# A change to a kernel

A Trainium2 kernel in raw Bass. Each change is traced through the code before it is run; then its result is given, and at the end why.

## The inputs

From the reference program:

~~~python
kernel_name = 'mk_adaln_d1_jaxref_r4_b2f533'
~~~

The reference program's inputs, by name, type and shape:

~~~text
L0_attn_x: float32 [8, 512, 256]
L0_attn_Wq: float32 [256, 256]
L0_attn_bq: float32 [256]
L0_attn_Wk: float32 [256, 256]
L0_attn_bk: float32 [256]
L0_attn_Wv: float32 [256, 256]
L0_attn_bv: float32 [256]
L0_attn_Wo: float32 [256, 256]
L0_attn_bo: float32 [256]
L0_attn_token_positions: int32 [512]
L0_ffn_switch_w: float32 [256, 8]
L0_ffn_switch_b: float32 [8]
L0_ffn_w1: float32 [8, 256, 1024]
L0_ffn_b1: float32 [8, 1024]
L0_ffn_w2: float32 [8, 1024, 256]
L0_ffn_b2: float32 [8, 256]
L0_c: float32 [8, 256]
L0_wmod: float32 [256, 1536]
~~~

## The kernel

This version passes the check below. Parts that the changes do not touch are left out, as marked.

~~~python
import concourse.bass as bass
from concourse import mybir
from contextlib import ExitStack, nullcontext
from math import prod
F32 = mybir.dt.float32
F16 = mybir.dt.float16
BF16 = mybir.dt.bfloat16
I32 = mybir.dt.int32
ALU = mybir.AluOpType
ACT = mybir.ActivationFunctionType
AX = mybir.AxisListType
B, S, D = 8, 512, 256
H = 16
DK = D // H
P = 128
QT = S // P
NT = B * QT
KC = D // P
# ... lines 19 to 21 left out
HG = 4
G = H // HG
NU = B * G
HW = 64
# ... lines 26 to 30 left out
LEAD = 5
# ... lines 32 to 36 left out
LAG = 7
# ... lines 38 to 52 left out
EXP_UPTO = [1 + max(i for i, s in enumerate(EXP_SHOTS) if s[0] == kb) for kb in range(QT)]
P_AT = [HG * sum(S - P * k for k in range(kb)) for kb in range(QT + 1)]
def ge(eng, sem, count):
    if isinstance(count, int) and count <= 0:
        return
    eng.wait_ge(sem, count)
def build(nc, x, wq, bq, wk, bk, wv, bv, wo, bo, switch_w, switch_b, w1, b1, w2, b2, c, wmod,
          rope_cos, rope_sin, out):
    with ExitStack() as whole:
        sems = {}
        def sem(name):
            if name not in sems:
# ... lines 65 to 71 stand in the diff
        ident = sb("ident", [P, P])
        sw_b = sb("sw_b", [P, E])
        w_dram = nc.dram_tensor("w_dram", [E, P, 2, 2 * KC * F], F16, kind="Internal").ap()
        attention_part(nc, sem, x, wq, bq, wk, bk, wv, bv, wo, bo, c, wmod, rope_cos, rope_sin, switch_w, switch_b,
                       w1, w2, row_dram, mods_dram, w_dram, logits, ident, sw_b)
        routed_part(nc, sem, ident, sw_b, logits, b1, b2, row_dram, w_dram, out)
def attention_part(nc, sem, x, wq, bq, wk, bk, wv, bv, wo, bo, c, wmod, rope_cos, rope_sin, switch_w, switch_b,
                   w1, w2, row_dram, mods_dram, w_dram, logits, ident, sw_b):
    with ExitStack() as ctx:
        def sb(name, shape, dt=F32):
            return ctx.enter_context(nc.sbuf_tensor(name, shape, dt))
        def bank(name):
            return ctx.enter_context(nc.psum_tensor(name, [P, 512], F32))
        def bank_pair(name):
            return ctx.enter_context(nc.psum_tensor(name, [P, 2, 512], F32))
        xs = sb("xs", [P, 2, QT, D])
# ... lines 88 to 94 stand in the diff
        row_eps = sb("row_eps", [P, 2])
        row_rstd = sb("row_rstd", [P, 2])
        h_tr = sb("h_tr", [P, QT, KC, P])
# ... lines 98 to 104 left out
        h_t = sb("h_t", [P, KC, P])
# ... lines 106 to 113 left out
        prob = sb("prob", [P, 2, P_AT[QT]])
# ... lines 115 to 118 left out
        att_t = sb("att_t", [P, QT, KC, P])
        raw = sb("raw", [P, 2, PIECE])
        halves = sb("halves", [P, 2, 2 * PIECE], F16)
        gated = sb("gated", [P, D])
        w_qkv = sb("w_qkv", [P, KC, 3 * D])
# ... lines 124 to 130 stand in the diff
        ps_a, ps_b = bank("ps_a"), bank("ps_b")
        ps_max, ps_sc = bank_pair("ps_max"), bank_pair("ps_sc")
        ps_pv, ps_nd = bank("ps_pv"), bank("ps_nd")
        nat = prob[:, 0, 0:3 * KC * D].rearrange("p (w c i) -> p w c i", w=3, c=KC)
        nat_o = prob[:, 1, 0:KC * D].rearrange("p (c i) -> p c i", c=KC)
        wmod_sb = prob[:, 0, 1536:1536 + KC * 6 * D].rearrange("p (c n) -> p c n", c=KC)
        c_sb = prob[0:B, 1, 512:512 + D]
# ... lines 138 to 147 stand in the diff
        rows_v = row_dram[:, 0:2 * D].rearrange("(b t p) d -> b p t d", t=QT, p=P)
        def piece_raw(m):
            e, c = m // 8, m % 8
# ... lines 151 to 162 left out
            return both[:, :, 0, :], both[:, :, 1, :], both, stored[:, 2 * (c - 4):2 * (c - 3), :, :]
        raw_loaded, w_scaled, w_hi, w_lo, w_stored = ([sem(f"{n}{m}") for m in range(2)] for n in
# ... lines 165 to 170 stand in the diff
        row_stats, row_mv_done, row_var, row_rs = sem("row_stats"), sem("row_mv_done"), sem("row_var"), sem("row_rs")
        hat_done, scaled_done, h_done = sem("hat_done"), sem("scaled_done"), sem("h_done")
        htr_ps, htr_kept = sem("htr_ps"), sem("htr_kept")
        logit_ps, logit_t_kept, logit_tp, logits_kept = (sem("logit_ps"), sem("logit_t_kept"), sem("logit_tp"),
                                                         sem("logits_kept"))
        w_loaded, wo_loaded, mod_loaded, c_loaded = sem("w_loaded"), sem("wo_loaded"), sem("mod_loaded"), sem("c_loaded")
        bias_loaded, rope_loaded = sem("bias_loaded"), sem("rope_loaded")
        bias_spread = sem("bias_spread")
        idents_done, consts_done = sem("idents_done"), sem("consts_done")
        wt_ps, wt_kept, c_exp_done, silu_done = sem("wt_ps"), sem("wt_kept"), sem("c_exp_done"), sem("silu_done")
        ct_ps, ct_kept, mod_ps, mod_kept = sem("ct_ps"), sem("ct_kept"), sem("mod_ps"), sem("mod_kept")
        gates_ps, gates_done, gates_saved = sem("gates_ps"), sem("gates_done"), sem("gates_saved")
# ... lines 183 to 198 left out
        o_ps, gated_done, x1_done = sem("o_ps"), sem("gated_done"), sem("x1_done")
        block = ctx.enter_context(nc.Block())
        def place(n):
            return (n // QT) % 2, n % QT
        def lead_banks(T):
            return (ps_b[:, :], ps_a[:, :]) if T % 2 == (LEAD - 1) % 2 else (ps_sc[:, 1, :], ps_sc[:, 0, :])
        tail_banks = (ps_a, ps_b, ps_sc[:, 0, :], ps_sc[:, 1, :])
        @block.sync
# ... lines 207 to 214 stand in the diff
            sp.dma_start(wmod_sb[:, :, 0:2 * D], wmod_v[:, :, 0:2 * D]).then_inc(mod_loaded, 16)
            sp.dma_start(cos_t[:, :, :], rope_cos.rearrange("(t p) d -> p t d", p=P)).then_inc(rope_loaded, 16)
# ... lines 217 to 222 stand in the diff
            sp.wait_ge(bias_split, 3)
            for n in range(3):
                sp.dma_start(bias3[n:n + 1, :].rearrange("a (r e) -> a r e", e=64), bias_parts[:, n, :]).then_inc(bias_spread, 16)
            sp.dma_start(xs[:, 1, :, :], x_v[1]).then_inc(xs_loaded[1], 16)
# ... lines 227 to 233 stand in the diff
            def store_rows(b):
                sp.wait_ge(x1_done, QT * (b + 1))
                sp.wait_ge(h_done, QT * (b + 1))
                sp.dma_start(rows_v[b], rows[:, b % 2, :, :]).then_inc(rows_stored[b % 2], 16)
            def load_xr(b):
                sp.wait_ge(rows_stored[b % 2], 16 * (b // 2))
                sp.dma_start(rows[:, b % 2, :, D:2 * D], x_v[b]).then_inc(xr_loaded[b % 2], 16)
            def spread_gate(b):
                sp.dma_start(row_dram[b * S:(b + 1) * S, AT_GATE:AT_GATE + D],
                             mods_dram[0, b, :].partition_broadcast(S)).then_inc(gate_rows_saved, 16)
            def load_piece(m):
                ge(sp, w_lo[m % 2], m // 2)
# ... lines 246 to 256 left out
            sp.wait_ge(gates_done, 1)
            sp.dma_start(mods_dram.rearrange("g b d -> b g d"), mod_r).then_inc(gates_saved, 16)
# ... lines 259 to 261 left out
            for U in range(NU):
                for m in (2 * U, 2 * U + 1):
                    if m + 2 < 2 * NU:
                        load_piece(m + 2)
                    store_piece(m)
                if U % 4 == 1 and U // 4 + 3 < B:
# ... lines 268 to 275 left out
            for b in range(NU // 4 - 2, B):
                store_rows(b)
            for half in range(2):
                sp.wait_ge(rows_stored[half], 16 * (B // 2))
                sp.wait_ge(w_stored[half], 16 * NU)
            sp.wait_ge(gate_rows_saved, 16 * B)
        @block.gpsimd
        def _(pool):
# ... lines 284 to 290 left out
            nc.gpsimd.memset(ones3[:, :], 1.0).then_inc(consts_done, 1)
# ... lines 292 to 303 left out
            def rotate(T):
                par, t = place(T)
                pool.wait_ge(rope_done, 3 * T + 3)
                ge(pool, hi_done, 2 * T)
                ge(pool, lo_done, 2 * T)
                nc.gpsimd.tensor_tensor(rot[:, :], rot_a[:, :], rot_b[:, :], ALU.add).then_inc(rot_done, 1)
                q_v = q_aug[:, par, t, :].rearrange("p (h w) -> p h w", w=HW)
                nc.gpsimd.memset(q_v[:, :, 3 * DK:3 * DK + 1], 0.0).then_inc(row_cleared, 1)
            def clear_future(U, kb):
                pool.wait_ge(exp_done, NSHOT * U + EXP_UPTO[kb])
                diag = prob[:, U % 2, P_AT[kb]:P_AT[kb + 1]].rearrange("p (h q) -> p h q", h=HG)[:, :, 0:P]
# ... lines 315 to 320 left out
            def row_hat(Y):
                par, t = place(Y)
                at = Y % 2
                if t == 0:
                    ge(pool, rows_stored[par], 16 * (Y // (2 * QT)))
                pool.wait_ge(row_rs, Y + 1)
                nc.gpsimd.tensor_scalar(rows[:, par, t, 0:D], rows[:, par, t, D:2 * D], row_mv[:, at, 0:1], row_rstd[:, at:at + 1],
                                        ALU.subtract, ALU.mult).then_inc(hat_done, 1)
            def row_modulate(Y):
                par, t = place(Y)
                if t == 0:
                    pool.wait_ge(mods_loaded[par], 16 * (Y // (2 * QT) + 1))
                h = rows[:, par, t, 0:D]
                pool.wait_ge(hat_done, Y + 1)
# ... lines 335 to 340 stand in the diff
                nc.gpsimd.tensor_tensor(lo, piece_raw(m)[0], hi, ALU.subtract).then_inc(w_lo[m % 2], 1)
            rstd_of(0)
# ... lines 343 to 363 left out
            for T in range(LEAD):
                rotate(T)
                if T + 2 <= LEAD:
# ... lines 367 to 372 stand in the diff
                if T + 1 < NT:
                    rstd_of(T + 1)
                clear_future(U, 1)
# ... lines 376 to 381 stand in the diff
                    row_hat(U - QT - 1)
                    row_modulate(U - QT - 1)
# ... lines 384 to 393 left out
        def _(pe):
            mm = nc.tensor.matmul
            pe.wait_ge(idents_done, 4)
            for _ in range(WARM):
                mm(ps_nd[:, 0:P], ident16[:, :], ident16[:, :], start=True, stop=True)
# ... lines 399 to 404 left out
            def modulation(first_part, ps):
                for n in range(2 * KC):
                    at = first_part * D + n * P
                    for k in range(KC):
# ... lines 409 to 414 stand in the diff
                              start=(n == 0 and k == 0), stop=(k == KC - 1), skip_group_check=True)
                return last
            pe.wait_ge(silu_done, 1)
            for k in range(KC):
                last = nc.tensor.transpose(ps_b[:, k * B:(k + 1) * B], c_silu[:, k * P:(k + 1) * P], ident[0:B, 0:B])
            last.then_inc(ct_ps, 1)
            pe.wait_ge(w_loaded, 48)
            for n, ps in enumerate((ps_sc[:, 0, :], ps_sc[:, 1, :], ps_max[:, 0, :])):
                weight_transposes(nat[:, n, :, :], ps)
            def x_transposes(T, ps, divided=0):
                pe.wait_ge(xhat_done, T + 1)
                ge(pe, att_done, divided)
# ... lines 427 to 429 left out
            def project_qk(T, k, ps, kept_before):
                if k == 0:
                    pe.wait_ge(ht_done, KC * T + KC)
                    ge(pe, qt_kept, kept_before)
                    mm(ps, ones3[:, :], bias3[:, 0:2 * D], start=True, stop=False)
                last = mm(ps, h_t[:, k, :], w_qkv[:, k, 0:2 * D], start=False, stop=(k == KC - 1))
                if k == KC - 1:
# ... lines 437 to 445 stand in the diff
                pe.wait_ge(hi_done, 2 * T + 2)
                pe.wait_ge(lo_done, 2 * T + 2)
# ... lines 448 to 458 left out
            def max_scores(V, s):
                par, g = place(V)
                qt, first, n = MAX_SHOTS[s]
                L = P * (qt + 1)
                if s == 0 and g == 0:
                    pe.wait_ge(qt_kept, V + QT)
                    pe.wait_ge(kt_kept, V + QT)
                ge(pe, max_done, NSHOT * V + s)
                for m in range(n):
                    pair = 2 * g + first + m
                    for j in range(2):
                        rows = slice(HW * j, HW * (j + 1))
                        mm(ps_max[:, j, m * L:(m + 1) * L], q_t[rows, par, pair, qt * P:(qt + 1) * P],
                           k_t[rows, par, pair, 0:L], start=(m == 0), stop=False, skip_group_check=True)
                for side in range(2):
                    for j in range(2):
                        rows = slice(HW * j, HW * (j + 1))
                        at = L - P + HW * side
                        o = ps_max[:, j, 0:n * L].rearrange("p (m l) -> p m l", m=n)[:, :, at:at + HW]
                        last = mm(o, tri_w[rows, side, :], tri[rows, 0:n, :], start=False, stop=(side == 1),
                                  skip_group_check=True)
                last.then_inc(max_ps, 1)
            def shift_rows(V):
                par, g = place(V)
                pe.wait_ge(negmax_done, V + 1)
                ge(pe, exp_done, NSHOT * V)
# ... lines 485 to 490 left out
            def scores(U, s):
                par, g = place(U)
# ... lines 493 to 498 left out
                for m in range(n):
                    pair = 2 * g + first + m
                    for j in range(2):
                        rows = slice(HW * j, HW * (j + 1))
                        last = mm(ps_sc[:, j, m * L:(m + 1) * L], k_t[rows, par, pair, kb * P:(kb + 1) * P],
                                  q_t[rows, par, pair, kb * P:S], start=(m == 0), stop=(m == n - 1),
                                  skip_group_check=True)
                last.then_inc(sc_ps, 1)
            def weigh(U, kb):
                par, g = place(U)
                pe.wait_ge(masked, QT * U + kb + 1)
                L = S - P * kb
                p_kb = prob[:, U % 2, P_AT[kb]:P_AT[kb + 1]].rearrange("p (j m q) -> p j m q", j=2, m=2)
                for m in range(2):
                    for j in range(2):
                        col = 2 * m + j
                        last = mm(ps_pv[32 * col:32 * col + 32, kb * P:S], v_sb[:, par, kb, HG * g + col, :],
                                  p_kb[:, j, m, :], start=(kb == 0), stop=(kb == QT - 1), skip_group_check=True)
                if kb == 0:
                    last.then_inc(pv0_ps, 1)
                if kb == QT - 1:
                    last.then_inc(pv_ps, 1)
            def tokens_first(W):
                pe.wait_ge(u_kept, W + 1)
                ge(pe, att_done, W)
                ge(pe, x1_done, W - QT + 1)
                for qt in range(QT):
                    last = nc.tensor.transpose(ps_nd[:, qt * P:(qt + 1) * P], u_sb[:, W % 2, qt * P:(qt + 1) * P], ident[:, :])
                last.then_inc(den_ps, 1)
            def att_transposes(X, ps):
                par, t = place(X)
                for k in range(KC):
                    last = nc.tensor.transpose(ps[:, k * P:(k + 1) * P], att[:, par, t, k * P:(k + 1) * P], ident[:, :])
                last.then_inc(att_tp, 1)
# ... lines 533 to 541 stand in the diff
                pe.wait_ge(h_done, Z + 1)
                for k in range(KC):
                    last = nc.tensor.transpose(ps[:, k * P:(k + 1) * P], rows[:, par, t, k * P:(k + 1) * P], ident[:, :])
                last.then_inc(htr_ps, 1)
            def logit_products(b, ps):
                pe.wait_ge(htr_kept, QT * (b + 1))
                for k in range(KC):
                    for t in range(QT):
                        last = mm(ps[32 * t:32 * t + 32, 2 * P:3 * P], sw[:, k, :], h_tr[:, t, k, :],
                                  start=(k == 0), stop=(k == KC - 1), skip_group_check=True)
                last.then_inc(logit_ps, 1)
            def logit_transposes(b, ps):
                pe.wait_ge(logit_t_kept, b + 1)
                nc.tensor.transpose(ps[:, 3 * P:4 * P], logit_t[:, :], ident[:, :]).then_inc(logit_tp, 1)
# ... lines 556 to 558 left out
            modulation(0, ps_nd)
# ... lines 560 to 562 left out
            pe.wait_ge(wt_kept, 3)
            for T in range(LEAD):
# ... lines 565 to 567 left out
                project_v(T, ps_v, T - 1)
                if T + 1 < LEAD:
                    x_transposes(T + 1, ps_pv)
# ... lines 571 to 576 stand in the diff
                    k_transposes(T - 1, ps_v)
            q_transposes(LEAD - 1, ps_b[:, :])
# ... lines 579 to 584 stand in the diff
                    pe.wait_ge(mod_rest_loaded, 16)
                    raw_part(ps_pv, 0, 4)
                if s == 1:
                    raw_part(ps_pv, 1, 3).then_inc(mods_ps, 1)
                if s == 2:
                    pe.wait_ge(ht_done, KC * LEAD + KC)
                    raw_part(ps_nd, 0, 5)
                if s == 3:
                    raw_part(ps_nd, 1, 2).then_inc(gates_ps, 1)
            shift_rows(0)
            for U in range(NU):
                T, V, X, Z = U + LEAD, U + 1, U - QT, U - LAG
                for s in range(NSHOT):
                    if V < NU:
# ... lines 599 to 618 stand in the diff
                        if T < NT:
                            project_v(T, ps_a[:, :], T)
                    if s == 3:
                        if U == 0:
                            pe.wait_ge(mods_kept, 1)
                        weigh(U, 0)
                    if s == 4:
                        if X >= 0:
                            pe.wait_ge(att_done, U)
                            ge(pe, x1_done, X)
                            att_transposes(X, ps_nd)
                        weigh(U, 1)
                    if s == 5:
                        if X >= 0:
                            project_out(X, ps_nd)
                        if T < NT:
                            q_transposes(T, ps_b[:, :])
                        if V < NU:
# ... lines 637 to 647 stand in the diff
            h_transposes(NT - LAG, ps_max[:, 1, :])
            pe.wait_ge(exp_done, NSHOT * NU)
            pe.wait_ge(att_done, NU)
            for X in range(NT - QT, NT):
                att_transposes(X, tail_banks[X % QT])
            h_transposes(NT - LAG + 1, ps_max[:, 0, :])
            for X in range(NT - QT, NT):
                project_out(X, tail_banks[X % QT])
            pe.wait_ge(htr_kept, NT - LAG + 1)
            h_transposes(NT - QT - 1, ps_max[:, 1, :])
            logit_products(B - 2, ps_max[:, 1, :])
            logit_transposes(B - 2, ps_max[:, 1, :])
            for X in range(NT - QT, NT):
                pe.wait_ge(htr_kept, X - 1)
                ge(pe, logits_kept, B - 1 if X % 2 else 0)
                h_transposes(X, ps_max[:, X % 2, :])
            logit_products(B - 1, ps_max[:, 0, :])
            logit_transposes(B - 1, ps_max[:, 0, :])
        @block.scalar
        def _(act):
            act.wait_ge(c_loaded, 16)
            nc.scalar.activation(c_exp, c_sb, ACT.Exp, scale=-1.0).then_inc(c_exp_done, 1)
            for n, ps in enumerate((ps_sc[:, 0, :], ps_sc[:, 1, :], ps_max[:, 0, :])):
                act.wait_ge(wt_ps, n + 1)
                nc.scalar.activation(w_qkv[:, :, n * D:(n + 1) * D], ps.rearrange("p (i o) -> p i o", i=KC),
                                     ACT.Copy).then_inc(wt_kept, 1)
            def keep_v(T, ps, after_unit=None):
                par, t = place(T)
# ... lines 676 to 680 left out
            def hi_parts(T):
                par, t = place(T)
# ... lines 683 to 687 left out
                for w, v in ((0, q_v), (1, k_v)):
                    nc.scalar.activation(v, r[:, w, :, None, :].to_broadcast([P, H, 2, DK]), ACT.Copy).then_inc(hi_done, 1)
            def keep_kt(T, ps):
                par, t = place(T)
                act.wait_ge(aug_ps, 2 * T + 2)
                nc.scalar.activation(k_t[:, par, :, t * P:(t + 1) * P],
                                     ps.bitcast(F16).rearrange("p (m q) -> p m q", q=P), ACT.Copy).then_inc(kt_kept, 1)
            def keep_att(X, ps):
                act.wait_ge(att_tp, X + 1)
                nc.scalar.activation(att_t[:, X % QT, :, :].rearrange("p k m -> p (k m)"), ps[:, 0:KC * P], ACT.Copy).then_inc(att_kept, 1)
            def keep_h(Z, ps):
                act.wait_ge(htr_ps, Z + 1)
                nc.scalar.activation(h_tr[:, Z % QT, :, :].rearrange("p k m -> p (k m)"), ps[:, 0:KC * P], ACT.Copy).then_inc(htr_kept, 1)
            def keep_logit_t(b, ps):
                act.wait_ge(logit_ps, b + 1)
                nc.scalar.activation(logit_t[:, :], ps[:, 2 * P:3 * P], ACT.Copy).then_inc(logit_t_kept, 1)
            def keep_logits(b, ps):
                act.wait_ge(logit_tp, b + 1)
                nc.scalar.activation(logits[:, QT * b:QT * (b + 1), :],
                                     ps[:, 3 * P:4 * P].rearrange("p (t e) -> p t e", t=QT)[:, :, 0:E], ACT.Copy).then_inc(logits_kept, 1)
            def keep_shift(V):
                par, g = place(V)
                for m in range(2):
                    act.wait_ge(shift_ps, 2 * V + 1 + m)
                    nc.scalar.activation(q_t[:, par, 2 * g + m, :], ps_sc[:, m, :].bitcast(F16)[:, 0:S], ACT.Copy).then_inc(shift_kept, 1)
            def exps(U, s):
# ... lines 714 to 716 left out
                p_kb = prob[:, U % 2, P_AT[kb]:P_AT[kb + 1]].rearrange("p (j mq) -> p j mq", j=2)
                nc.scalar.activation(p_kb[:, :, first * L:(first + n) * L], ps_sc[:, :, 0:n * L], ACT.Exp,
                                     scale=SCALE).then_inc(exp_done, 1)
            def high_piece(m):
                act.wait_ge(raw_loaded[m % 2], 16 * (m // 2) + 16)
                ge(act, w_stored[m % 2], 16 * (m // 2))
# ... lines 723 to 729 left out
            for T in range(LEAD):
                keep_v(T, lead_banks(T)[1])
                if T == 0:
                    act.wait_ge(wt_ps, 4)
                    nc.scalar.activation(w_o[:, :, :], ps_max[:, 1, :].rearrange("p (i o) -> p i o", i=KC), ACT.Copy).then_inc(wt_kept, 1)
                if T:
                    keep_kt(T - 1, lead_banks(T - 1)[1])
                hi_parts(T)
            keep_kt(LEAD - 1, ps_a[:, :])
            keep_shift(0)
            for U in range(NU):
                T, V, X, Z = U + LEAD, U + 1, U - QT, U - LAG
                if U == 1:
                    act.wait_ge(gates_saved, 16)
# ... lines 744 to 756 stand in the diff
                    if s == 2:
                        high_piece(2 * U)
                    if s == 4 and X >= 0:
                        keep_att(X, ps_nd)
# ... lines 761 to 768 stand in the diff
                keep_att(X, tail_banks[X % QT])
            keep_h(NT - LAG + 1, ps_max[:, 0, :])
            keep_h(NT - QT - 1, ps_max[:, 1, :])
            keep_logit_t(B - 2, ps_max[:, 1, :])
            keep_logits(B - 2, ps_max[:, 1, :])
            for X in range(NT - QT, NT):
                keep_h(X, ps_max[:, X % 2, :])
            keep_logit_t(B - 1, ps_max[:, 0, :])
            keep_logits(B - 1, ps_max[:, 0, :])
        @block.vector
        def _(dve):
            done = [0]
            def link(ins):
                done[0] += 1
                ins.then_inc(setup_chain, 1)
                dve.wait_ge(setup_chain, done[0])
            one_plus = mod_s[:, 0, :]
            dve.wait_ge(c_exp_done, 1)
# ... lines 787 to 793 stand in the diff
                    dve.wait_ge(bias_split, n + 1)
                    link(nc.vector.tensor_tensor(bias_f[:, :], bias_f[:, :], bias_parts[:, n, :], ALU.subtract))
            def keep_modulation(ps):
                dve.wait_ge(mod_ps, 1)
                nc.vector.tensor_copy(mod_t[:, 0:KC, :], ps[:, 0:KC * B].rearrange("p (n b) -> p n b", b=B)).then_inc(mod_kept, 1)
                nc.vector.tensor_scalar(mod_t[:, KC:2 * KC, :], ps[:, KC * B:2 * KC * B].rearrange("p (n b) -> p n b", b=B),
                                        1.0, None, ALU.add).then_inc(mod_kept, 1)
            def keep_gates():
                dve.wait_ge(gates_ps, 1)
                g = mod_r[:, 0:2, :]
                nc.vector.tensor_copy(g, ps_nd[0:B, :].rearrange("p (g d) -> p g d", g=2)).then_inc(gates_kept, 1)
                dve.wait_ge(gates_kept, 1)
                link(nc.vector.tensor_scalar(mod_s, g, 0.0, 2.0, ALU.is_ge, ALU.mult))
# ... lines 807 to 814 stand in the diff
                nc.vector.tensor_copy(mod_r[:, 3, :], ps_pv[0:B, D:2 * D]).then_inc(mods_kept, 1)
            def statistics(T):
                par, t = place(T)
# ... lines 818 to 823 left out
                nc.vector.tensor_scalar(var_eps[:, :], mean_var[:, 1:2], LN_EPS, None, ALU.add).then_inc(var_done, 1)
            def normalise(T):
                par, t = place(T)
                dve.wait_ge(rstd_done, T + 1)
                nc.vector.tensor_scalar(xhat[:, :], xs[:, par, t, :], mean_var[:, 0:1], rstd[:, :],
                                        ALU.subtract, ALU.mult).then_inc(xhat_done, 1)
            def modulate(T, ps):
                b = T // QT
                dve.wait_ge(xt_ps, T + 1)
                for k in range(KC):
                    nc.vector.tensor_scalar(h_t[:, k, :], ps[:, k * P:(k + 1) * P],
                                            mod_t[:, KC + k, b:b + 1], mod_t[:, k, b:b + 1],
                                            ALU.mult, ALU.add).then_inc(ht_done, 1)
            def rope(T, ps):
# ... lines 838 to 840 left out
                nc.vector.tensor_tensor(rot_a[:, :].rearrange("p (h d) -> p h d", d=DK), qk,
                                        cos_t[:, t, None, :].to_broadcast([P, 2 * H, DK]), ALU.mult).then_inc(rope_done, 1)
# ... lines 843 to 845 left out
                for e in range(2):
                    nc.vector.tensor_tensor(b2[:, :, :, e], qk2[:, :, :, 1 - e],
                                            s2[:, None, :, e].to_broadcast([P, 2 * H, DK // 2]), ALU.mult).then_inc(rope_done, 1)
            def lo_parts(T):
                par, t = place(T)
# ... lines 851 to 856 left out
            def keep_qt(T, ps):
                par, t = place(T)
# ... lines 859 to 861 left out
            def maxima(V, s):
                qt, first, n = MAX_SHOTS[s]
                L = P * (qt + 1)
                dve.wait_ge(max_ps, NSHOT * V + s + 1)
                dst = row_max[:, V % 2, qt, :].rearrange("p (m j) -> p j m", j=2)[:, :, first:first + n]
                nc.vector.tensor_reduce(dst, ps_max[:, :, 0:n * L].rearrange("p j (m l) -> p j m l", m=n),
                                        AX.X, ALU.max).then_inc(max_done, 1)
            def negated(V):
                par, g = place(V)
                dve.wait_ge(max_done, NSHOT * V + NSHOT)
                q_v = q_aug[:, par, :, :].rearrange("p t (h w) -> p t h w", w=HW)
                nc.vector.tensor_scalar(q_v[:, :, HG * g:HG * (g + 1), 3 * DK], row_max[:, V % 2, :, :],
                                        -1.0, None, ALU.mult).then_inc(negmax_done, 1)
            def divide(W):
                par, g = place(W)
                dve.wait_ge(den_ps, W + 1)
                sums = ps_nd[:, :].rearrange("p (t c d) -> p t c d", t=QT, c=HG)
                nc.vector.reciprocal(recip[:, :, :], sums[:, :, :, DK]).then_inc(recip_done, 1)
                dve.wait_ge(recip_done, W + 1)
                nc.vector.tensor_tensor(att[:, par, :, HG * DK * g:HG * DK * (g + 1)].rearrange("p t (c d) -> p t c d", c=HG),
                                        sums[:, :, :, 0:DK], recip[:, :, :, None].to_broadcast([P, QT, HG, DK]),
                                        ALU.mult).then_inc(att_done, 1)
            def residual(X, ps):
                par, t = place(X)
# ... lines 886 to 891 stand in the diff
                x1 = rows[:, par, t, D:2 * D]
                nc.vector.tensor_tensor(x1, x1, gated[:, :], ALU.add).then_inc(x1_done, 1)
            def row_statistics(Y):
                par, t = place(Y)
                at = Y % 2
                dve.wait_ge(x1_done, Y + 1)
                nc.vector.bn_stats(row_bn[:, :], rows[:, par, t, D:2 * D]).then_inc(row_stats, 1)
                dve.wait_ge(row_stats, Y + 1)
                ge(dve, hat_done, Y - 1)
                nc.vector.bn_aggr(row_mv[:, at, :], row_bn[:, :]).then_inc(row_mv_done, 1)
                dve.wait_ge(row_mv_done, Y + 1)
                nc.vector.tensor_scalar(row_eps[:, at:at + 1], row_mv[:, at, 1:2], LN_EPS, None, ALU.add).then_inc(row_var, 1)
            statistics(0)
            dve.wait_ge(ct_ps, 1)
            nc.vector.tensor_copy(c_t, ps_b[:, 0:KC * B].rearrange("p (c b) -> p c b", c=KC)).then_inc(ct_kept, 1)
            normalise(0)
            keep_modulation(ps_nd)
# ... lines 909 to 913 left out
            for T in range(LEAD):
                rope(T, lead_banks(T)[0])
                if T + 1 < LEAD:
                    modulate(T + 1, ps_pv)
                if T + 2 <= LEAD:
                    statistics(T + 2)
                if T:
# ... lines 921 to 926 stand in the diff
            for s in range(NSHOT):
                maxima(0, s)
# ... lines 929 to 932 left out
            for U in range(NU):
                T, V, X = U + LEAD, U + 1, U - QT
                for s in range(NSHOT):
                    if V < NU:
                        maxima(V, s)
                    if s == 0 and X > 0:
                        residual(X - 1, ps_nd)
# ... lines 940 to 950 left out
                if V < NU:
                    negated(V)
# ... lines 953 to 956 left out
                if T + 1 < NT:
                    modulate(T + 1, ps_nd)
            def row_hat(Y):
                par, t = place(Y)
                at = Y % 2
                dve.wait_ge(row_rs, Y + 1)
                if t == 0:
                    ge(dve, rows_stored[par], 16 * (Y // (2 * QT)))
                nc.vector.tensor_scalar(rows[:, par, t, 0:D], rows[:, par, t, D:2 * D], row_mv[:, at, 0:1], row_rstd[:, at:at + 1],
                                        ALU.subtract, ALU.mult).then_inc(hat_done, 1)
            def row_modulate(Y):
                par, t = place(Y)
                h = rows[:, par, t, 0:D]
                dve.wait_ge(hat_done, Y + 1)
                nc.vector.tensor_tensor(h, h, mod_rows[:, par, 1, :], ALU.mult).then_inc(scaled_done, 1)
                dve.wait_ge(scaled_done, Y + 1)
                nc.vector.tensor_tensor(h, h, mod_rows[:, par, 2, :], ALU.add).then_inc(h_done, 1)
            first = NT - QT
            residual(first - 1, ps_nd)
            row_statistics(first - 1)
            divide(NU - 1)
# ... lines 978 to 987 left out
def routed_part(nc, sem, ident, sw_b, logits, b1, b2, row_dram, w_dram, out):
    with ExitStack() as ctx:
        def sb(name, shape, dt=F32):
            return ctx.enter_context(nc.sbuf_tensor(name, shape, dt))
# ... lines 992 to 1066 left out
        def _(sp):
# ... lines 1068 to 1070 left out
            sp.dma_start(b2_rows[:, :, :].rearrange("p e d -> p (e d)"), b2.rearrange("e d -> (e d)").partition_broadcast(P)).then_inc(b2_in, 16)
# ... lines 1072 to 1118 left out
        def _(pe):
            mm = nc.tensor.matmul
            for _ in range(WARM_EARLY):
                mm(ps_h[0][0][:, 0:P], ident[:, :], ident[:, :], start=True, stop=True)
# ... lines 1123 to 1126 left out
            mm(ps_rank[:, 0:NT * E], ahead[:, :], onehot.rearrange("p t e -> p (t e)"), start=True, stop=True)
            for T in range(NT):
                done = mm(ps_rank[:, (T + 1) * E:(NT + 1) * E].rearrange("p (t e) -> p t e", e=E), ones[:, :],
                          onehot[:, T, None, :].to_broadcast([P, NT - T, E]), start=False, stop=True, skip_group_check=True)
# ... lines 1131 to 1212 left out
        def _(act):
# ... lines 1214 to 1218 left out
            for n in range(NB_FIRST):
                nc.scalar.activation(slots[:, n, :], ones[:, 0:1].to_broadcast([P, ROW]), ACT.Copy, scale=0.0).then_inc(slots_clear, 1)
# ... lines 1221 to 1253 left out
        def _(dve):
            done = [0]
            def link(ins):
                done[0] += 1
                ins.then_inc(chain, 1)
                dve.wait_ge(chain, done[0])
# ... lines 1260 to 1268 left out
            tt(onehot, iota_e, first[:, :, None].to_broadcast([P, NT, E]), ALU.is_equal).then_inc(onehot_done, 1)
# ... lines 1270 to 1293 left out
            nc.vector.scalar_tensor_tensor(out=slot_row, in0=slot_tile, scalar=-float(P), in1=slot_f,
                                           op0=ALU.mult, op1=ALU.add).then_inc(in_tile_done, 1)
            tt(parts[:, :, 0, :], in_tile[:, :, :], tile_no[:, :, None].to_broadcast([P, NT, NSLOT_T]), ALU.mult).then_inc(tile_part_done, 1)
            dve.wait_ge(in_tile_done, 1)
            for n in range(4):
                sl = slice(n * NT // 4, (n + 1) * NT // 4)
                tt(in_row[:, sl, :], slot_row[:, sl, None].to_broadcast([P, NT // 4, P]),
                   iota_r[:, None, :].to_broadcast([P, NT // 4, P]), ALU.is_equal).then_inc(in_row_done, 1)
# ... lines 1302 to 1306 left out
            ts(token[:, :], token_f, -float(P), None, ALU.add).then_inc(slots_found, 1)
# ... lines 1308 to 1311 left out
            ts(need_e[:, :], expert_f, float(E - 1), 1.0, ALU.min, ALU.add).then_inc(experts_found, 1)
            def p_quarter(n):
                sl = slice(n * NT // 4, (n + 1) * NT // 4)
                for a in range(3):
                    tt(p_parts[:, sl, a, :], in_tile[:, sl, :], p_half[:, a, sl, None].to_broadcast([P, NT // 4, NSLOT_T]),
                       ALU.mult).then_inc(p_parts_done, 1)
# ... lines 1318 to 1343 left out
            def keep_y(j):
# ... lines 1345 to 1347 left out
                nc.vector.tensor_tensor(y[:, j % 2, :], ps_y[j % 2][:, D:2 * D], row, ALU.add).then_inc(summed, 1)
                dve.wait_ge(summed, 2 * j + 1)
                nc.vector.tensor_tensor(y[:, j % 2, :], y[:, j % 2, :], ps_y[j % 2][:, 0:D], ALU.add).then_inc(summed, 1)
                dve.wait_ge(summed, 2 * j + 2)
                nc.vector.scalar_tensor_tensor(out=y[:, j % 2, :], in0=y[:, j % 2, :], scalar=slot_p[:, j:j + 1],
                                               in1=slots[:, j % NB, AT_GATE:AT_GATE + D], op0=ALU.mult, op1=ALU.mult).then_inc(gated, 1)
                dve.wait_ge(gated, j + 1)
                nc.vector.tensor_tensor(y[:, j % 2, :], y[:, j % 2, :], slots[:, j % NB, AT_X1:AT_X1 + D],
                                        ALU.add).then_inc(y_kept, 1)
# ... lines 1357 to 1396 left out
~~~

## The check

Each version is built for the chip and then run in the instruction-level simulator with its race detector on. The run must end, and the outputs must be finite and agree with the reference within bounds. A version can fail by a data race, a semaphore race, a deadlock, NaN or inf, wrong values, a read of memory that it has not written, or a refusal by the build. The simulator fills memory that was never written with NaN and refuses most reads of bytes that still belong to an earlier tile.

## Change 1, to the kernel above

~~~diff
--- before.py
+++ after.py
@@ -65,7 +65,7 @@
                 sems[name] = whole.enter_context(nc.semaphore(name))
             return sems[name]
         row_dram = nc.dram_tensor("row_dram", [B * S, ROW], F32, kind="Internal").ap()
-        mods_dram = nc.dram_tensor("mods_dram", [4, B, D], F32, kind="Internal").ap()
+        mods_dram = nc.dram_tensor("mods_dram", [5, B, D], F32, kind="Internal").ap()
         def sb(name, shape, dt=F32):
             return whole.enter_context(nc.sbuf_tensor(name, shape, dt))
         logits = sb("logits", [P, NT, E])
@@ -88,7 +88,9 @@
         rows = sb("rows", [P, 2, QT, 2 * D])
         ident16 = sb("ident16", [P, P], F16)
         mod_t = sb("mod_t", [P, 2 * KC, B])
-        mod_rows = sb("mod_rows", [P, 2, 3, D])
+        mod_rows = sb("mod_rows", [P, 2, 4, D])
+        bv_t = sb("bv_t", [P, KC])
+        bv_all = sb("bv_all", [P, KC, B])
         bn = sb("bn", [P, 6])
         row_bn = sb("row_bn", [P, 6])
         row_mv = sb("row_mv", [P, 2, 2])
@@ -124,7 +126,7 @@
         w_o = sb("w_o", [P, KC, D])
         cos_t = sb("cos_t", [P, QT, DK])
         sin_t = sb("sin_t", [P, QT, DK])
-        bias3 = sb("bias3", [3, 4 * D], BF16)
+        bias3 = sb("bias3", [3, 2 * D], BF16)
         ones3 = sb("ones3", [3, P], BF16)
         tri_w = sb("tri_w", [P, 2, P], BF16)
         tri = sb("tri", [P, 2, HW], BF16)
@@ -138,10 +140,11 @@
         c_exp = prob[0:B, 1, 768:768 + D]
         c_silu = prob[0:B, 1, 1024:1024 + D]
         c_t = prob[:, 1, 1280:1280 + KC * B].rearrange("p (c b) -> p c b", c=KC)
-        mod_r = prob[0:B, 1, 1536:1536 + 4 * D].rearrange("p (g d) -> p g d", g=4)
-        mod_s = prob[0:B, 1, 2560:2560 + 2 * D].rearrange("p (g d) -> p g d", g=2)
-        mod_m = prob[0:B, 1, 3072:3072 + 2 * D].rearrange("p (g d) -> p g d", g=2)
-        BR = 4 * D // 64
+        mod_r = prob[0:B, 1, 1536:1536 + 5 * D].rearrange("p (g d) -> p g d", g=5)
+        mod_s = prob[0:B, 1, 2816:2816 + 2 * D].rearrange("p (g d) -> p g d", g=2)
+        mod_m = prob[0:B, 1, 3328:3328 + 2 * D].rearrange("p (g d) -> p g d", g=2)
+        bo_rows = prob[0:B, 1, 3840:3840 + D]
+        BR = 2 * D // 64
         bias_f = sb("bias_f", [BR, 64])
         bias_parts = sb("bias_parts", [BR, 3, 64], BF16)
         x_v = x.rearrange("b (t p) d -> b p t d", p=P)
@@ -165,6 +168,8 @@
                                                       ("raw_loaded", "w_scaled", "w_hi", "w_lo", "w_stored"))
         xs_loaded = [sem("xs_loaded0"), sem("xs_loaded1")]
         xr_loaded = [sem("xr_loaded0"), sem("xr_loaded1")]
+        const_loaded, bv_spread, const_ps, const_added, const_kept = (sem("const_loaded"), sem("bv_spread"), sem("const_ps"),
+                                                                     sem("const_added"), sem("const_kept"))
         mods_loaded = [sem("mods_loaded0"), sem("mods_loaded1")]
         rows_stored = [sem("rows_stored0"), sem("rows_stored1")]
         sw_loaded, sw_b_loaded, sw_cleared = sem("sw_loaded"), sem("sw_b_loaded"), sem("sw_cleared")
@@ -207,8 +212,8 @@
         def _(sp):
             sp.dma_start(c_sb, c).then_inc(c_loaded, 16)
             sp.dma_start(xs[:, 0, :, :], x_v[0]).then_inc(xs_loaded[0], 16)
-            for n, b_ in enumerate((bq, bk, bv, bo)):
-                sp.dma_start(bias_f[n * BR // 4:(n + 1) * BR // 4, :], b_.rearrange("(a n) -> a n", n=64)).then_inc(bias_loaded, 16)
+            for n, b_ in enumerate((bq, bk)):
+                sp.dma_start(bias_f[n * BR // 2:(n + 1) * BR // 2, :], b_.rearrange("(a n) -> a n", n=64)).then_inc(bias_loaded, 16)
             for n, w in enumerate((wq, wk, wv)):
                 sp.dma_start(nat[:, n, :, :], w.rearrange("(c p) i -> p c i", p=P)).then_inc(w_loaded, 16)
             wmod_v = wmod.rearrange("(c p) n -> p c n", p=P)
@@ -217,6 +222,8 @@
             sp.dma_start(sin_t[:, :, :], rope_sin.rearrange("(t p) d -> p t d", p=P)).then_inc(rope_loaded, 16)
             sp.dma_start(nat_o, wo.rearrange("(c p) i -> p c i", p=P)).then_inc(wo_loaded, 16)
             sp.dma_start(wmod_sb[:, :, 2 * D:6 * D], wmod_v[:, :, 2 * D:6 * D]).then_inc(mod_rest_loaded, 16)
+            sp.dma_start(bv_t[:, :], bv.rearrange("(c p) -> p c", p=P), allow_slow_non_contiguous=True).then_inc(const_loaded, 16)
+            sp.dma_start(bo_rows, bo.partition_broadcast(B)).then_inc(const_loaded, 16)
             sp.wait_ge(sw_cleared, 1)
             sp.dma_start(sw[:, :, 0:E], switch_w.rearrange("(c p) e -> p c e", p=P)).then_inc(sw_loaded, 16)
             sp.dma_start(sw_b[:, :], switch_b.partition_broadcast(P)).then_inc(sw_b_loaded, 16)
@@ -227,7 +234,7 @@
             for b in range(2):
                 sp.dma_start(rows[:, b, :, D:2 * D], x_v[b]).then_inc(xr_loaded[b], 16)
             def load_mods(b):
-                sp.dma_start(mod_rows[:, b % 2, :, :], mods_dram[1:4, b, :].partition_broadcast(P)).then_inc(mods_loaded[b % 2], 16)
+                sp.dma_start(mod_rows[:, b % 2, :, :], mods_dram[1:5, b, :].partition_broadcast(P)).then_inc(mods_loaded[b % 2], 16)
             def load_xs(b):
                 sp.wait_ge(xhat_done, QT * (b - 1))
                 sp.dma_start(xs[:, b % 2, :, :], x_v[b]).then_inc(xs_loaded[b % 2], 16)
@@ -335,6 +342,13 @@
                 nc.gpsimd.tensor_tensor(h, h, mod_rows[:, par, 1, :], ALU.mult).then_inc(scaled_done, 1)
                 pool.wait_ge(scaled_done, Y + 1)
                 nc.gpsimd.tensor_tensor(h, h, mod_rows[:, par, 2, :], ALU.add).then_inc(h_done, 1)
+            def add_const(X):
+                par, t = place(X)
+                if t == 0:
+                    pool.wait_ge(xr_loaded[par], 16 * (X // (2 * QT) + 1))
+                    pool.wait_ge(mods_loaded[par], 16 * (X // (2 * QT) + 1))
+                x_row = rows[:, par, t, D:2 * D]
+                nc.gpsimd.tensor_tensor(x_row, x_row, mod_rows[:, par, 3, :], ALU.add).then_inc(const_added, 1)
             def low_piece(m):
                 pool.wait_ge(w_scaled[m % 2], m // 2 + 1)
                 hi, lo, _, _ = piece_halves(m)
@@ -367,6 +381,8 @@
                     rstd_of(T + 2)
             for U in range(NU):
                 T = U + LEAD
+                if U >= QT - 1:
+                    add_const(U - QT + 1)
                 clear_future(U, 0)
                 if T < NT:
                     rotate(T)
@@ -376,6 +392,9 @@
                 low_piece(2 * U)
                 clear_future(U, 2)
                 clear_future(U, 3)
+                if U == NU - 1:
+                    for X in range(NT - QT + 1, NT):
+                        add_const(X)
                 low_piece(2 * U + 1)
                 if U >= QT + 1:
                     row_power(U - QT - 1)
@@ -409,6 +428,12 @@
                         last = mm(ps[:, n * B:(n + 1) * B], wmod_sb[:, k, at:at + P], c_t[:, k, :],
                                   start=(n == 0 and k == 0), stop=(k == KC - 1), skip_group_check=True)
                 last.then_inc(mod_ps, 1)
+            def constant_row(ps):
+                pe.wait_ge(wt_kept, 4)
+                pe.wait_ge(bv_spread, 1)
+                for k in range(KC):
+                    last = mm(ps[0:B, 0:D], bv_all[:, k, :], w_o[:, k, :], start=(k == 0), stop=(k == KC - 1))
+                last.then_inc(const_ps, 1)
             def raw_part(ps, n, part):
                 for k in range(KC):
                     last = mm(ps[0:B, n * D:(n + 1) * D], c_t[:, k, :], wmod_sb[:, k, part * D:(part + 1) * D],
@@ -437,9 +462,8 @@
                     last.then_inc(qk_ps, 1)
             def project_v(T, ps, kept_before):
                 ge(pe, kt_kept, kept_before)
-                mm(ps[:, 0:D], ones3[:, :], bias3[:, 2 * D:3 * D], start=True, stop=False)
                 for k in range(KC):
-                    last = mm(ps[:, 0:D], h_t[:, k, :], w_qkv[:, k, 2 * D:3 * D], start=False, stop=(k == KC - 1))
+                    last = mm(ps[:, 0:D], h_t[:, k, :], w_qkv[:, k, 2 * D:3 * D], start=(k == 0), stop=(k == KC - 1))
                 last.then_inc(v_ps, 1)
             def q_transposes(T, ps):
                 par, t = place(T)
@@ -533,9 +557,8 @@
             def project_out(X, ps):
                 pe.wait_ge(att_kept, X + 1)
                 o = ps[:, KC * P:KC * P + D]
-                mm(o, ones3[:, :], bias3[:, 3 * D:4 * D], start=True, stop=False, skip_group_check=True)
                 for k in range(KC):
-                    last = mm(o, att_t[:, X % QT, k, :], w_o[:, k, :], start=False, stop=(k == KC - 1), skip_group_check=True)
+                    last = mm(o, att_t[:, X % QT, k, :], w_o[:, k, :], start=(k == 0), stop=(k == KC - 1), skip_group_check=True)
                 last.then_inc(o_ps, 1)
             def h_transposes(Z, ps):
                 par, t = place(Z)
@@ -571,6 +594,8 @@
                 if T == 0:
                     pe.wait_ge(wo_loaded, 16)
                     weight_transposes(nat_o, ps_max[:, 1, :])
+                if T == 2:
+                    constant_row(ps_max[:, 1, :])
                 if T:
                     ps_q, ps_v = lead_banks(T - 1)
                     q_transposes(T - 1, ps_q)
@@ -579,6 +604,7 @@
             k_transposes(LEAD - 1, ps_a[:, :])
             x_transposes(LEAD, ps_nd)
             pe.wait_ge(consts_done, 24)
+            pe.wait_ge(const_kept, 1)
             for s in range(NSHOT):
                 max_scores(0, s)
                 if s == 0:
@@ -599,20 +625,20 @@
                         max_scores(V, s)
                     scores(U, s)
                     if s == 0 and U:
+                        weigh(U - 1, 2)
                         weigh(U - 1, 3)
+                    if s == 1 and Z > 0 and Z % QT == 0:
+                        pe.wait_ge(gated_done, X)
+                        logit_products(Z // QT - 1, ps_nd)
                     if s < KC and T < NT:
                         project_qk(T, s, ps_b[:, :], T)
-                    if s == 0 and Z >= 0:
+                    if s == 1 and Z >= 0:
+                        if Z > 0 and Z % QT == 0:
+                            logit_transposes(Z // QT - 1, ps_nd)
                         pe.wait_ge(gated_done, X)
                         h_transposes(Z, ps_nd)
-                    if s == 1 and Z >= 0:
-                        pe.wait_ge(htr_kept, Z + 1)
-                        if Z % QT == QT - 1:
-                            logit_products(Z // QT, ps_nd)
-                        if Z % QT == 0 and Z:
-                            logit_transposes(Z // QT - 1, ps_nd)
                     if s == 2:
-                        ge(pe, logit_t_kept, (Z + 1) // QT)
+                        ge(pe, htr_kept, Z + 1)
                         ge(pe, logits_kept, Z // QT)
                         if U:
                             tokens_first(U - 1)
@@ -637,11 +663,11 @@
                             shift_rows(V)
                         if T < NT:
                             k_transposes(T, ps_a[:, :])
-                        weigh(U, 2)
                         if T + 1 < NT:
                             if U == 0:
                                 pe.wait_ge(gates_kept, 1)
                             x_transposes(T + 1, ps_nd, U)
+            weigh(NU - 1, 2)
             weigh(NU - 1, 3)
             tokens_first(NU - 1)
             pe.wait_ge(max_done, NSHOT * NU)
@@ -744,13 +770,14 @@
                 for s in range(NSHOT):
                     exps(U, s)
                     if s == 0 and U:
+                        if U - 1 + LEAD < NT:
+                            keep_kt(U - 1 + LEAD, ps_a[:, :])
                         keep_u(U - 1)
-                    if s == 0 and Z >= 0:
+                    if s == 1 and Z > 0 and Z % QT == 0:
+                        keep_logit_t(Z // QT - 1, ps_nd)
+                        keep_logits(Z // QT - 1, ps_nd)
+                    if s == 1 and Z >= 0:
                         keep_h(Z, ps_nd)
-                    if s == 1 and Z >= 0 and Z % QT == QT - 1:
-                        keep_logit_t(Z // QT, ps_nd)
-                    if s == 1 and Z > 0 and Z % QT == 0:
-                        keep_logits(Z // QT - 1, ps_nd)
                     if s == 3 and T < NT:
                         keep_v(T, ps_a[:, :], U if U % G == G - 1 else None)
                         hi_parts(T)
@@ -761,8 +788,6 @@
                 high_piece(2 * U + 1)
                 if V < NU:
                     keep_shift(V)
-                if T < NT:
-                    keep_kt(T, ps_a[:, :])
             keep_u(NU - 1)
             keep_h(NT - LAG, ps_max[:, 1, :])
             for X in range(NT - QT, NT):
@@ -787,7 +812,7 @@
             link(nc.vector.tensor_scalar(c_exp, c_exp, 1.0, None, ALU.add))
             link(nc.vector.reciprocal(one_plus, c_exp))
             nc.vector.tensor_tensor(c_silu, c_sb, one_plus, ALU.mult).then_inc(silu_done, 1)
-            dve.wait_ge(bias_loaded, 64)
+            dve.wait_ge(bias_loaded, 32)
             for n in range(3):
                 nc.vector.tensor_copy(bias_parts[:, n, :], bias_f[:, :]).then_inc(bias_split, 1)
                 if n < 2:
@@ -807,8 +832,8 @@
                 link(nc.vector.tensor_scalar(mod_m, g, -1.0, None, ALU.mult))
                 link(nc.vector.tensor_tensor(mod_m, mod_m, g, ALU.max))
                 link(nc.vector.tensor_scalar(mod_m, mod_m, ADA_MIN, None, ALU.max))
-                nc.vector.scalar_tensor_tensor(out=g, in0=mod_s, scalar=-1.0, in1=mod_m, op0=ALU.add,
-                                               op1=ALU.mult).then_inc(gates_done, 1)
+                link(nc.vector.scalar_tensor_tensor(out=g, in0=mod_s, scalar=-1.0, in1=mod_m, op0=ALU.add, op1=ALU.mult))
+                nc.vector.tensor_tensor(mod_r[:, 4, :], mod_r[:, 4, :], mod_r[:, 1, :], ALU.mult).then_inc(gates_done, 1)
             def keep_mods():
                 dve.wait_ge(mods_ps, 1)
                 link(nc.vector.tensor_scalar(mod_r[:, 2, :], ps_pv[0:B, 0:D], 1.0, None, ALU.add))
@@ -886,6 +911,7 @@
                 if t == 0:
                     dve.wait_ge(xr_loaded[par], 16 * (X // (2 * QT) + 1))
                     dve.wait_ge(mods_loaded[par], 16 * (X // (2 * QT) + 1))
+                dve.wait_ge(const_added, X + 1)
                 dve.wait_ge(o_ps, X + 1)
                 nc.vector.tensor_tensor(gated[:, :], ps[:, KC * P:KC * P + D], mod_rows[:, par, 0, :], ALU.mult).then_inc(gated_done, 1)
                 dve.wait_ge(gated_done, X + 1)
@@ -921,6 +947,13 @@
                     keep_qt(T - 1, lead_banks(T - 1)[0])
                 if T + 2 <= LEAD:
                     normalise(T + 2)
+                if T == 1:
+                    dve.wait_ge(const_loaded, 32)
+                    nc.vector.tensor_copy(bv_all[:, :, :], bv_t[:, :, None].to_broadcast([P, KC, B])).then_inc(bv_spread, 1)
+                if T == 3:
+                    dve.wait_ge(const_ps, 1)
+                    nc.vector.tensor_tensor(mod_r[:, 4, :], ps_max[0:B, 1, 0:D], bo_rows, ALU.add).then_inc(const_kept, 1)
+                    dve.wait_ge(const_kept, 1)
                 lo_parts(T)
             keep_qt(LEAD - 1, ps_b[:, :])
             modulate(LEAD, ps_nd)
~~~

### Trace

1. The hunks in order:
- `mods_dram` grows to 5 groups, `mod_rows` to 4. `bv_t` and `bv_all` are new.
- `bias3` shrinks to 2*D columns and BR to 8. `mod_r` gets 5 groups; `mod_s` and `mod_m` move; `bo_rows` is new in `prob` half 1.
- New semaphores: `const_loaded`, `bv_spread`, `const_ps`, `const_added`, `const_kept`.
- Sync loads only bq and bk into `bias_f`, adds two loads for bv and bo, and `load_mods` takes groups 1:5.
- GPSIMD gains `add_const`.
- PE gains `constant_row` in `ps_max[:, 1, :]`; bias matmuls leave `project_v` and `project_out`; logit work, `h_transposes` and `weigh(U, 2)` move.
- ACT moves `keep_kt` from the end of unit U to s == 0 of unit U+1, and `keep_h` and the logit copies to s == 1.
- DVE waits `bias_loaded` at 32, multiplies group 4 by the gate, waits `const_added`, and makes `bv_all` and the constant row.

2. Does the new layout in `prob[:, 1]` overlap? `P_AT[QT]` = 4*(512+384+256+128) = 5120. `mod_r` is 1536 to 2816, `mod_s` 2816 to 3328, `mod_m` 3328 to 3840, `bo_rows` 3840 to 4096. `c_t` ends at 1280+16. These are disjoint and inside 5120. Unit 1's exps overwrite this half behind `act.wait_ge(gates_saved, 16)`, which follows `gates_done`, itself after the last use of `bo_rows` on DVE. Closed.

3. Are the bias shapes consistent? Two vectors of 256 are 8 rows of 64, BR = 8, and `bias_loaded` reaches 2*16 = 32. `bias3[n:n+1, :]` is 512 = 8*64. The only remaining reader uses `bias3[:, 0:2 * D]`. Consistent.

4. Does the constant row have its operands and bank? `constant_row` waits `wt_kept` 4, the ACT copy that fills `w_o` from `ps_max[:, 1, :]`, and so also frees that bank. `bv_spread` comes from DVE at T == 1 after `const_loaded` 32, two loads that sync issues with no intervening wait on this result. DVE at T == 3 waits `const_ps`, which PE raises at T == 2. PE then waits `const_kept` before `max_scores(0, 0)` writes `ps_max`. The matmul starts at k == 0. The order holds, and no cycle appears in the lead. The `allow_slow_non_contiguous` argument cannot be checked on the printed lines.

5. Is the algebra right? Softmax weights sum to one, so bv passes through to bv·wo + bo. Group 4 is multiplied by `mod_r[:, 1, :]`, stored as `mods_dram[1]`, which becomes `mod_rows[:, par, 0, :]`, the attention gate used in `residual`. The preceding `link` waits for the gate write. Right.

6. `project_v` lost its first matmul; its `start` moves to k == 0. Its `h_t` was awaited by `project_qk` with k == 0, earlier on PE. `project_out` still waits `att_kept` first. Both close.

7. What does moving `keep_kt` do to its waiters? `kt_kept` rises by 1 per `keep_kt`. The lead loop runs `keep_kt(0..3)` and then `keep_kt(LEAD - 1)`, giving 5. Formerly unit U ended with `keep_kt(T)`, so units 0, 1, 2 gave 6, 7, 8. Now unit U runs, after `exps(U, s)` at s == 0 and only if U, `keep_kt(U - 1 + LEAD, ...)`. Unit 0 adds none; unit 1 gives 6, unit 2 gives 7, unit 3 gives 8, the last one after `exps(3, 0)`.

8. One waiter is `project_v(T, ps_a, T)` at s == 2: in unit 3 it needs 8, and ACT supplies that at s == 0 of the same unit, after `exps(3, 0)`. This waiter alone would be served.

9. The other waiter is `max_scores`: at `s == 0 and g == 0` it runs `pe.wait_ge(qt_kept, V + QT)` and `pe.wait_ge(kt_kept, V + QT)`. Units by hand: U = 0, 1, 2 have V = 1, 2, 3, so g is not 0 and no such wait runs. U = 3 has V = 4, `place(4)` = (1, 0), so g = 0, and `kt_kept` must reach 8.

10. Can ACT reach 8 first? The PE loop at s == 0 is `if V < NU: max_scores(V, s)` followed by `scores(U, s)`. So `scores(3, 0)` stands behind the wait for 8 on the PE queue. ACT's eighth `keep_kt`, `keep_kt(7)`, stands behind `exps(3, 0)`, which reads `ps_sc` as written by `scores(3, 0)`. `scores` ends with `last.then_inc(sc_ps, 1)`. The wait inside `exps` is in lines left out, but a read of the scores of unit 3 needs its 3*NSHOT+1-th increment; without it the exp would race with the matmuls. Could another increment of `kt_kept` supply the eighth? Only `keep_kt` raises it in the printed lines, and the call at the end of the unit is removed.

11. The cycle is therefore: PE at `max_scores(4, 0)` holds at `kt_kept` 8 with the count at 7; ACT holds in `exps(3, 0)` for `sc_ps`; `sc_ps` comes from PE after the held wait. `keep_kt(7)`'s own input, `k_transposes(7)` at s == 5 of unit 2, is already issued, so only ACT's queue order blocks it. Before the change `keep_kt(7)` ran at the end of unit 2, ahead of `exps(3, 0)`, so no such cycle existed.

12. Remaining places, briefly. `weigh(U, 2)` is deferred to the next unit, before `weigh(U, 3)`, and keeps PE order by kb. `logit_products(Z // QT - 1)` at Z = 4 needs `htr_kept` 4, which `keep_h(3)` gives in the preceding unit. `add_const` waits for both `xr_loaded` and `mods_loaded` at t == 0 and precedes `residual` by `const_added`. `load_mods` still fills the added group. These are reached only after unit 3 or offer nothing earlier.

13. Weighing: the lead and units 0 to 2 show no earlier fault. The wait in step 11 is met on every schedule, since both orders are program order on single queues. The forecast is a hang in unit 3, with PE and ACT waiting on each other. The one unseen link is the wait in `exps`, which the shared bank requires.

Verdict before the run: it deadlocks (chance of passing: 4 in 100).

### Result

The version deadlocked.

~~~text
DeadlockException: Deadlock detected!
simulate(): machine quiescent with 23 timeline(s) still parked — deadlock:
  core 0 I-120: parked on SemWait { wait: SyncWait { sync_type: semaphore, id: 106, ant_name: Some("w_lo0"), wait_mode: sem_ge_imm, wait_value: Some(4), wait_reg: None }, receive_overhead_ns: 0 }
  core 0 I-2146: parked on SemWait { wait: SyncWait { sync_type: semaphore, id: 186, ant_name: Some("kt_kept"), wait_mode: sem_ge_imm, wait_value: Some(8), wait_reg: None }, receive_overhead_ns: 12 }
  core 0 I-623: parked on SemWait { wait: SyncWait { sync_type: semaphore, id: 193, ant_name: Some("exp_done"), wait_mode: sem_ge_imm, wait_value: Some(20), wait_reg: None }, receive_overhead_ns: 35 }
  core 0 I-6564: parked on SemWait { wait: SyncWait { sync_type: semaphore, id: 192, ant_name: Some("sc_ps"), wait_mode: sem_ge_imm, wait_value: Some(19), wait_reg: None }, receive_overhead_ns: 8 }
  core 0 I-7987: parked on SemWait { wait: SyncWait { sync_type: semaphore, id: 187, ant_name: Some("max_ps"), wait_mode: sem_ge_imm, wait_value: Some(25), wait_reg: None }, receive_overhead_ns: 7 }
[cut]
~~~

## Trying a fix

Step 11 holds: `kt_kept` 8 is PE in `max_scores(4, 0)`, `sc_ps` 19 is likely ACT in `exps(3, 0)`, and `max_ps` 25 is DVE behind PE. `keep_kt` must precede that exp in units with `U % QT == QT - 1`; other units can keep the later place.

~~~diff
--- before.py
+++ after.py
@@ -769,7 +769,9 @@
                     act.wait_ge(gates_saved, 16)
                 for s in range(NSHOT):
+                    if s == 0 and U % QT == QT - 1 and U - 1 + LEAD < NT:
+                        keep_kt(U - 1 + LEAD, ps_a[:, :])
                     exps(U, s)
                     if s == 0 and U:
-                        if U - 1 + LEAD < NT:
+                        if U % QT != QT - 1 and U - 1 + LEAD < NT:
                             keep_kt(U - 1 + LEAD, ps_a[:, :])
                         keep_u(U - 1)
~~~

In unit 3 `keep_kt(7)` needs only transposes issued in unit 2, so `kt_kept` reaches 8 before ACT waits for `scores(3, 0)`; units 7 to 27 repeat this. Each T is still copied once. The risk is a hidden fault: `add_const(8)` in unit 11 needs rows whose loads stand in left-out lines, two units before `residual(8)`. The moved logit work counts correctly. Chance of passing: 82 in 100.

The patched version failed with a data race.

~~~text
PsumBankConflict: PSUM bank conflict (core 0): Activation READ(ps_nd) and the earlier PE WRITE(ps_nd) both use PSUM bank 7, partitions 0-31, and nothing orders them: the earlier instruction is PE instruction #1496 and engine Activation is only synchronized with PE instructions through #1494. Two engines may not access one 2048-byte PSUM bank within the same 32-partition quadrant at the same time, reads included and whether or not their bytes overlap (here partitions 0-127 on PE and 0-127 on Activation): the bank is one single-ported RAM per partition and the hardware does not arbitrate. On trn2 the NEFF runs to completion and NRT reports TRAINIUM_NC_ERROR_TYPE_PSUM_COLLISION (NRT_EXEC_COMPLETED_WITH_ERR, code 1004), a colliding read can return corrupted data and a colliding Activation or DVE write is mostly dropped; measured for every pairing of a PE write, an Activation read or write and a DVE read or write in one block, clean across quadrants and across banks. Order the two with a semaphore wait, or put them on different banks. (neuron-cc's scheduler fences such pairs, in a pass co
~~~

### A second try, on top of the first

The deadlock on `kt_kept` no longer shows; another fault, which it hid, does. The message, cut at its end, has an ACT read of `ps_nd` in bank 7 unordered against PE #1496, with ACT synchronized through #1494. The likely pair is at s == 1 with `Z` a positive multiple of `QT`. `logit_transposes` is one instruction, on whose `logit_tp` `keep_logits` waits; PE then runs the two transposes of `h_transposes(Z, ps_nd)`, guarded only by `gated_done` and `h_done`. That fits 1494 to 1496. The columns differ, but the bank is shared. The change moved these calls into one shot, and its wait for `logits_kept` comes only at s == 2. PE must wait for `logits_kept` at `Z // QT` straight after `logit_transposes`, so `keep_logits` finishes first.

~~~diff
--- before.py
+++ after.py
@@ -636,4 +636,5 @@
                         if Z > 0 and Z % QT == 0:
                             logit_transposes(Z // QT - 1, ps_nd)
+                            pe.wait_ge(logits_kept, Z // QT)
                         pe.wait_ge(gated_done, X)
                         h_transposes(Z, ps_nd)
~~~

`keep_logits(Z // QT - 1)` brings the count to `Z // QT`. ACT runs it before `keep_h(Z)` and needs only `logit_tp`, already issued, so no cycle forms. `logit_transposes` is separated from `keep_logit_t` by `logit_t_kept`, and `tokens_first` follows `htr_kept`. What remains is a later fault in the tail or in left-out waits; the tail's bank reuse is already guarded by `logits_kept` and `htr_kept`. Chance of passing: 85 in 100.

The patched version passed the check.

The run confirms that the patched version ends with no deadlock or bank conflict in the simulator; it was not run on a chip. The last patch cures the collision by ordering `h_transposes` after `keep_logits`, giving up their overlap in `ps_nd`. The first patch gives up the deferral of `keep_kt` in every fourth unit from 3 to 27. The wait on `logits_kept` at s == 2 is now redundant where the new one runs. The first try's `sc_ps` reading rested on a left-out wait.

## Why change 1 failed

The rule comes from the code: a wait must not need an increment queued behind work that the waiter itself releases only after that wait. The original kernel ran `keep_kt(7)` at the end of unit 2, ahead of `exps(3, 0)`. A chip would hang too: the Trainium skill's PSUM page makes ScalarE's queue strict FIFO, with matmuls in program order.

The second fault has another rule, which the same page gives: two engines need an order wherever they touch one PSUM bank and quadrant, whatever the columns. Before the change, `h_transposes` ran at s == 0 and `logit_transposes` followed at s == 1, behind `pe.wait_ge(htr_kept, Z + 1)`. No PE write to `ps_nd` stood between the logit transposes and the wait for `logits_kept` at s == 2.

The trace in hindsight. The forecast was right, and steps 9 to 11 decided it. One line of step 1 is false, without effect on the verdict: the logit copies did not move to s == 1, where they already stood. `keep_logit_t` moved from the unit with Z % QT == QT - 1 to the next one, and both copies now come before `keep_h`. Step 10 rested on the left-out wait in `exps`; the parked `sc_ps` at 19 bears it out. The run reached unit 3, so the build took `allow_slow_non_contiguous`, the doubt of step 4.

Step 12 passed over a second fault, which the run after the first patch showed as a bank conflict on `ps_nd`. It checked the count that `logit_products` needs, but not the bank that `h_transposes` shares with `keep_logits` at Z = 4.

To carry over. When a copy that raises a semaphore is moved later on an in-order queue, list every waiter by loop trip, and check for each that the copy does not now stand behind work that depends, directly or through other queues, on what that waiter's queue issues only after the wait. When PSUM work is moved, check also that each access to a bank is ordered against every access that another engine makes to that bank in the same 32-partition quadrant.
